# A change to a kernel

A Trainium2 kernel in raw Bass. Each change is traced through the code before it is run; then its result is given, and at the end why.

## The inputs

From the reference program:

~~~python
kernel_name = 'mk_audio_tower_d1_tok_audfeat2048_r4_aa2db9'
~~~

The reference program's inputs, by name, type and shape:

~~~text
x: float32 [64, 750, 1]
L0_tok_W: float32 [512, 128]
L0_tok_b: float32 [512]
L0_attn_Wq: float32 [512, 512]
L0_attn_Wk: float32 [512, 512]
L0_attn_Wv: float32 [512, 512]
L0_attn_Wo: float32 [512, 512]
L0_ffn_w_gate_up: float32 [4096, 512]
L0_ffn_w_down: float32 [512, 2048]
~~~

## The kernel

This version passes the check below. Parts that the changes do not touch are left out, as marked.

~~~python
from contextlib import ExitStack
import concourse.bass as bass
from concourse import mybir
F32 = mybir.dt.float32
F32R = mybir.dt.float32r
ALU = mybir.AluOpType
ACT = mybir.ActivationFunctionType
AX_X = mybir.AxisListType.X
P = 128
B, SEQ = 64, 750
PATCH, STRIDE = 128, 64
NPOS = len(range(0, SEQ - PATCH + 1, STRIDE))
TOK = NPOS * B
NT = TOK // P
D, H, HD = 512, 16, 32
KT = D // P
NG, GB, NQ = 2, 32, 4
HQ = H // NQ
DH = HQ * HD
INTER = 2048
NB = INTER // P
FW = 2 * KT * P + D
BR = 32
EPS = 1e-5
BIG = 3.4028234663852886e38
LOWEST = 2.0 ** 127
CUTS = {"ident": P, "cos": NPOS * HD, "sin": NPOS * HD, "band": NPOS * NPOS, "rank": NPOS, "batch": P, "quad": NQ,
        "quarter": P, "pick": P, "low": 1, "sign": 1, "place": 9 * HQ * NPOS}
CONSTS = sum(CUTS.values())
QUADRANTS = [[(0, n) for n in range(0, 4)], [(0, n) for n in range(4, 8)],
             [(g, n) for g in range(2) for n in (8, 9)],
             [(1, n) for n in range(0, 4)], [(1, n) for n in range(4, 8)]]
PARTS = [(0, 4), (4, 8), (8, 10)]
ROTATE = [("k", 0, 0), ("k", 0, 1), ("q", 0, 0), ("q", 0, 1), ("k", 0, 2), ("q", 0, 2)]
PROJECT = ROTATE + [(x, g, n) for x, g in (("v", 0), ("k", 1), ("q", 1), ("v", 1)) for n in range(len(PARTS))]
DRAIN = [item for item in PROJECT if item not in ROTATE]
CHUNKS = [(0, 7), (7, 9)]
TURN = [(x, n) for n in range(len(PARTS)) for x in "kq"]
NORMS = [(0, t) for t in range(NT)] + [(1, t) for t in (1, 0, 2, 4, 3)]
LN2 = {t: n for n, (ln, t) in enumerate(NORMS) if ln == 1}
WHOLE = 2
UNITS = [(0, 1, (0, 4), (7, 6, 5, 4)), (0, 0, (0, 4), (3, 2, 1, 0)), (0, 2, (0, 2), (9, 8)),
         (1, 2, (2, 4), (9, 8)), (1, 4, (0, 4), (7, 6, 5, 4)), (1, 3, (0, 4), (3, 2, 1, 0))]
VALUES = [(unit[0], i) for unit in UNITS for i in unit[3]]
WO = [1, 0, 2, 4, 3]
SOFTMAX = [(0, 0, (0, 7)), (0, 0, (7, 10)), (0, 1, (4, 10)), (0, 1, (0, 4)),
           (1, 0, (0, 10)), (1, 1, (0, 10))]
MASKED = [step for step in SOFTMAX if step[1] == 1]
MEAN_BANK, FOLD_BANK, BIAS_BANK, EMBED_BANK, SCALE_BANK = 7, 0, 7, [4, 5, 6, 1, 2], [5, 0]
PROJECT_BANK = [1, 2, 3, 5, 4, 6, 0, 1, 2, 3, 4, 5, 6, 0, 1, 7, 2, 4]
CHUNK_BANK, SCORE_BANK = [3, 4], [5, 6]
UNIT_BANK = [5, 6, 2, 3, 4, 2]
WO_BANK = {1: 3, 0: 1, 2: 7, 4: 3, 3: 7}
LN2_BANK = {1: 3, 0: 1, 2: 4, 4: 2, 3: 3}
A, Z = 0, 1
FIRST, TILES = (0, 2), (2, 3)
GATE = (((5, 0), (6, 0)), ((5, 0), (7, 0)))
UP = (((5, 2 * P), (6, 2 * P)), ((6, 0), (0, 0)))
DOWN = ((0, 1), (2, 3, 4))
SLOTS = 4
NS = 2
S0 = NB - NS
S1, S2 = 2, 11
NL = NB - S2
def slot_of(g, i):
    return next((t, q) for t, tile in enumerate(QUADRANTS) for q, item in enumerate(tile) if item == (g, i))
def part_of(i):
    return next(n for n, (a, b) in enumerate(PARTS) if a <= i < b)
def columns(unit):
    _, t, (a, b), _ = UNITS[unit]
    return slice(P * t + GB * a, P * t + GB * b)
def audio_tower(nc, patches, w_tok, w_dims, b_tok, w_k, w_q, w_v, w_o, w_ffn, consts, out):
    ctx = ExitStack()
    with ctx:
        def sb(name, shape, dt=F32, stack=ctx):
            return stack.enter_context(nc.sbuf_tensor(name, shape, dt))
        def sem(name):
            return ctx.enter_context(nc.semaphore(name))
        def f32(ap):
            return ap.bitcast(F32)
        ps = ctx.enter_context(nc.psum_tensor("ps", [P, 8, 512], F32))
# ... lines 82 to 93 left out
        gu = sb("gu", [P, 2, 3 * P])
# ... lines 95 to 121 left out
        wd = sb("wd", [P, 2, 2, D], F32R)
        hT = sb("hT", [P, 2, 2, 3 * P], F32R)
        ob = sb("ob", [P, 3, D])
# ... lines 125 to 161 left out
        gu_mm, silu_done, gu_prod, down_mm, out_sb = (
            [sem(f"{n}_{p}") for p in "ab"] for n in ("gu_mm", "silu_done", "gu_prod", "down_mm", "out_sb"))
        wgu_hi, wgu_lo, wd_hi, wd_lo, hT_hi, hT_lo = (sem(n) for n in ("wgu_hi", "wgu_lo", "wd_hi", "wd_lo", "hT_hi", "hT_lo"))
# ... lines 165 to 168 left out
        def repeated(ap, dim, n):
            ap = ap.unsqueeze(dim)
            return ap.broadcast_to([n if d == dim else size for d, size in enumerate(ap.shape)])
        def mm3(pe, dst, lhs, rhs, first, last):
            for n, (a, b) in enumerate(((0, 0), (0, 1), (1, 0))):
                ins = pe.matmul(dst, lhs[a], rhs[b], start=first and n == 0, stop=last and n == 2)
            return ins
        def rotated(eng, g, i):
            n = part_of(i) + 1
            if g:
                eng.wait_ge(turned, 2 * n)
            else:
                eng.wait_ge(key_sum, n)
                eng.wait_ge(query_sum, n)
        def values_arrived(eng, g):
            eng.wait_ge(drained, 1 + DRAIN.index(("v", g, len(PARTS) - 1)))
        def products(i):
            return prod[:, i * (i + 1) // 2:(i + 1) * (i + 2) // 2]
        def key_products(eng, g, i):
            if g:
                eng.wait_ge(pv_mm, VALUES.index((g - 1, i)) + 1)
            return eng.tensor_tensor(products(i), repeated(q_all[:, g, i], 1, i + 1), k_all[:, g, 0:i + 1], ALU.mult)
        def value_products(eng, g, i):
            return eng.tensor_tensor(products(i).rearrange("p j (h d) -> p j h d", d=HD),
                                     v_all[:, g, 0:i + 1].rearrange("p j (h d) -> p j h d", d=HD),
                                     repeated(pr[:, i, :, 0:i + 1].rearrange("p h j -> p j h"), 3, HD), ALU.mult)
        def value_number(item):
            return VALUES.index(item) + 1
        def stage_count(p, i, slot):
            before = (slot < SLOTS - 1) + p * NB // SLOTS
            return i * (16 // SLOTS) + (16 * (before + 1) - slot * (16 // SLOTS))
        def down_count(p, i, slot):
            return i * (16 // SLOTS) + (16 * (1 + p * NB // SLOTS) - slot * (16 // SLOTS))
        def gate_up_parts(i):
            if i < S0 and i % 3 == 2:
                return wd[:, :, :, :].rearrange("p r a n -> p (r a n)").rearrange("p (a n) -> p a n", a=2)
            return wgu[:, i % 3 if i < S0 else i % 2]
        def sums_landed(eng, i):
            eng.wait_ge(low_sum[i % 3], 16 * ((i - S1) // 3 + 1))
        def store(eng, t, q, buffer):
            g, i = QUADRANTS[t][q]
            eng.dma_start(out[GB * g:GB * (g + 1), i, :], ob[GB * q:GB * (q + 1), buffer, :]).then_inc(dma_out, 16)
        block = ctx.enter_context(nc.Block())
        @block.sync
        def _(sp):
            sp.dma_start(pat[:, :], patches).then_inc(dma_pat, 16)
            sp.dma_start(wtok[:, :], w_tok).then_inc(dma_tok, 16)
            sp.dma_start(bias_raw[:, :], b_tok.broadcast_to([2 * BR, D])).then_inc(dma_bias, 16)
            sp.dma_start(dims[:, :, :].rearrange("p k n -> p (k n)"), w_dims).then_inc(dma_dims, 16)
            sp.dma_start(stage[:, 0, :], w_k).then_inc(dma_stage[0], 16)
            sp.dma_start(const[:, :], consts).then_inc(dma_const, 16)
            sp.dma_start(stage[:, 1, :], w_q).then_inc(dma_stage[1], 16)
            sp.dma_start(stage[:, 2, :], w_v).then_inc(dma_stage[2], 16)
            sp.dma_start(wo[:, :, :].rearrange("p k n -> p (k n)"), w_o).then_inc(dma_wo, 16)
            def gate_up_load(i):
                slot = i % SLOTS
                sp.dma_start(stage[:, slot, 0:2 * KT * P], w_ffn[i, :, 0:2 * KT * P]).then_inc(dma_stage[slot], 16)
            def down_load(i):
                slot = i % SLOTS
                sp.dma_start(stage[:, slot, 2 * KT * P:FW], w_ffn[i, :, 2 * KT * P:FW]).then_inc(dma_down[slot], 16)
            def tile_out(p, u, quarters):
                sp.wait_ge(out_sb[p], u + 1)
                for q in quarters:
                    store(sp, FIRST[p] + u, q, u)
            def next_gate_up(i):
                if i < S1:
                    sp.wait_ge(gu_mm[A], 2 * (i + 1))
                elif i < S2:
                    sp.wait_ge(high_set, i - S1 + 1)
                    sums_landed(sp, i)
                else:
                    sp.wait_ge(wgu_lo, i - S2 + 1)
                gate_up_load((i + SLOTS) % NB)
            def next_down(i):
                if i < S0:
                    sp.wait_ge(down_mm[A], i + 1)
                else:
                    sp.wait_ge(wd_lo, i - S0 + 1)
                down_load((i + SLOTS) % NB)
            gate_up_load(3)
            down_load(3)
            for x in range(3):
                sp.wait_ge(fold_bias_mm, x + 1)
                gate_up_load(x)
                down_load(x)
# ... lines 254 to 271 left out
            with sp.Fori(0, NB // SLOTS - 1) as n:
                for u in range(SLOTS):
                    sp.wait_ge(wgu_lo, SLOTS * n + (NL + u + 1))
                    sp.dma_start(stage[:, u, 0:2 * KT * P],
                                 w_ffn[bass.ds(SLOTS * n + (SLOTS + u), 1), :, 0:2 * KT * P].rearrange("o p n -> (o p) n"))\
                      .then_inc(dma_stage[u], 16)
                    sp.wait_ge(wd_lo, SLOTS * n + (NS + u + 1))
                    sp.dma_start(stage[:, u, 2 * KT * P:FW],
                                 w_ffn[bass.ds(SLOTS * n + (SLOTS + u), 1), :, 2 * KT * P:FW].rearrange("o p n -> (o p) n"))\
                      .then_inc(dma_down[u], 16)
            for u in range(TILES[Z]):
                tile_out(Z, u, range(NQ // 2))
            sp.wait_ge(dma_out, 16 * NQ * NT)
        @block.gpsimd
        def _(pool):
            def low(dst, src, hi, done):
                pool.tensor_tensor(dst, src, f32(hi), ALU.subtract).then_inc(done, 1)
            def power(n):
                t = NORMS[n][1]
                pool.wait_ge(ln_var, n + 1)
                pool.tensor_tensor(rs0[:, t], var[:, t], neghalf[:, :], ALU.pow).then_inc(ln_pow, 1)
            def key_add(n):
                m = ROTATE.index(("k", 0, n))
                pool.wait_ge(rot_read, m + 1)
                a, b = PARTS[n]
                pool.tensor_tensor(k_all[:, 0, a:b].rearrange("p i n -> p (i n)"), by_cos[:, m % 2, 0:DH * (b - a)],
                                   by_sin[:, m % 2, 0:DH * (b - a)], ALU.add).then_inc(key_sum, 1)
            def spread_bias(x):
                pool.wait_ge(fold_bias_set, x + 1)
                for n in range(len(PARTS)):
                    pool.dma_start(spread[GB * n:GB * n + 2 * NQ, x], fold_bias[0:P:GB // 2, x]).then_inc(dma_spread[x], 16)
            def low_weights(i):
                pool.wait_ge(minus_set, i - S1 + 1)
                pool.dma_start(gate_up_parts(i)[:, 1], stage[:, i % SLOTS, 0:2 * KT * P], accum_op=ALU.add).then_inc(low_sum[i % 3], 16)
            def low_wo():
                pool.wait_ge(wo_minus, 1)
                pool.dma_start(wo_parts[:, 1], wo[:, :, :], accum_op=ALU.add).then_inc(dma_wo_low, 16)
            def lo_down(i, ring, slot):
                pool.wait_ge(wd_hi, i + (NS + 1))
                low(wd[:, ring, 1], stage[:, slot, 2 * KT * P:FW], wd[:, ring, 0], wd_lo)
            pool.memset(neghalf[:, :], -0.5).then_inc(neghalf_set, 1)
            pool.wait_ge(neghalf_set, 1)
            pool.wait_ge(neghalf_set, 1)
            for n in range(3):
                power(n)
            key_add(0)
            key_add(1)
            spread_bias(0)
            key_add(2)
            spread_bias(1)
            spread_bias(2)
            power(3)
            power(4)
            low_weights(2)
            power(LN2[1])
            low_weights(3)
            power(LN2[0])
            low_weights(4)
            low_weights(5)
            for i in range(6, S2):
                low_weights(i)
            low_wo()
            power(LN2[2])
            power(LN2[4])
            power(LN2[3])
            with pool.Fori(0, NB // SLOTS) as n:
                for u in range(SLOTS):
                    lo_down(SLOTS * n + u, u % 2, u)
        @block.scalar
        def _(act):
            def split_hi(dst, src, done):
                act.activation(dst, src, ACT.Copy).then_inc(done, 1)
            def embedded(t):
                act.wait_ge(tok_mm, t + 1)
                act.activation(h[:, t], ps[:, EMBED_BANK[t], :], ACT.Copy).then_inc(h_sb, 1)
            def folded(x):
                act.wait_ge(fold_mm, x + 1)
                act.activation(fold[:, x], ps[:, FOLD_BANK, :], ACT.Copy).then_inc(fold_sb, 1)
            def folded_bias(x):
                act.wait_ge(fold_bias_mm, x + 1)
                bank = ps[:, BIAS_BANK, 0:DH]
                split_hi(fold_hi[:, x], bank, fold_bias_hi)
                act.activation(fold_part[:, x], bank, ACT.Copy, scale=cut["low"]).then_inc(fold_bias_read, 1)
            def chunk_out(n):
                a, b = CHUNKS[n]
                rows = HQ * (b * (b + 1) - a * (a + 1)) // 2
                act.wait_ge(chunk_mm, n + 1)
                act.wait_ge(sums_set, 1)
                act.activation(sums[0:rows, n], ps[0:rows, CHUNK_BANK[n], 0:P], ACT.Copy).then_inc(chunk_sb, 1)
            def place(n):
                a, b = CHUNKS[n]
                act.wait_ge(place_mm, n + 1)
                if n == 0:
                    act.wait_ge(sums_set, 2)
                act.activation(sm[:, a:b].rearrange("p i h j -> p (i h j)"), ps[:, SCORE_BANK[n], 0:HQ * NPOS * (b - a)], ACT.Copy)\
                   .then_inc(placed, 1)
# ... lines 368 to 381 left out
            def hi_xT(n):
                t = NORMS[n][1]
                act.wait_ge(xnT_mm, n + 1 - NT)
                split_hi(xT[:, 0, :, P * t:P * (t + 1)],
                         ps[:, LN2_BANK[t], :].rearrange("p (k n) -> p k n", k=KT), xT_hi)
            def exponential(n):
                part = slice(*SOFTMAX[n][2])
                act.wait_ge(exp_in, n + 1)
                act.activation(pr[:, part], pr[:, part], ACT.Exp).then_inc(exp_out, 1)
            def hi_attn(u):
                act.wait_ge(pv_mm, VALUES.index((UNITS[u][0], UNITS[u][3][-1])) + 1)
                a, b = UNITS[u][2]
                split_hi(xT[:, 0, :, columns(u)] if u >= WHOLE else attn[:, :, columns(u)],
                         ps[:, UNIT_BANK[u], :].rearrange("p (k n) -> p k n", k=KT)[:, :, GB * a:GB * b], attn_sb)
            def minus_wo():
                act.wait_ge(dma_wo, 16)
                act.wait_ge(score_sum, NPOS)
                act.activation(wo_parts[:, 1], wo[:, :, :], ACT.Copy, scale=-1.0)
            def hi_wo():
                act.activation(wo_parts[:, 0], wo[:, :, :], ACT.Copy).then_inc(wo_minus, 1)
            def whole_tokens(t):
                act.wait_ge(xnT_mm, LN2[t] + 1 - NT)
                split_hi(xf[:, :, P * t:P * (t + 1)], ps[:, LN2_BANK[t], :].rearrange("p (k n) -> p k n", k=KT), xf_sb)
            def hi_gu(i, ring, slot):
                act.wait_ge(dma_stage[slot], stage_count(Z, i, slot))
                split_hi(wgu[:, ring, 0], stage[:, slot, 0:2 * KT * P], wgu_hi)
            def hi_whole():
                act.wait_ge(xf_sb, 2)
                split_hi(xs[:, 0], xf, xs_hi)
            def minus_weights(i):
                act.wait_ge(dma_stage[i % SLOTS], stage_count(A, i, i % SLOTS))
                if i == S1:
                    act.wait_ge(dma_spread[2], 16 * len(PARTS))
                elif i == S1 + 1:
                    act.wait_ge(tokens_mm, 1)
                elif i == S1 + 2:
                    act.wait_ge(project_mm, len(PROJECT))
                elif i > S1 + 2:
                    act.wait_ge(gu_mm[A], 2 * (i - 2))
# ... lines 421 to 423 left out
            def hi_weights(i):
                slot = i % SLOTS
                act.wait_ge(dma_stage[slot], stage_count(A, i, slot))
                act.wait_ge(gu_mm[A], 2 * (i - 2 if i < S0 else i - 1))
                split_hi(gate_up_parts(i)[:, 0], stage[:, slot, 0:2 * KT * P], wgu_hi)
            def hi_weights_down(i):
                act.wait_ge(dma_down[i % SLOTS], down_count(A, i, i % SLOTS))
                hi_down(i, i % 2, i % SLOTS)
            def hi_down(i, ring, slot):
                split_hi(wd[:, ring, 0], stage[:, slot, 2 * KT * P:FW], wd_hi)
            act.wait_ge(dma_bias, 16)
            split_hi(bias_hi[:, :], bias_raw[:, :], bias_high)
            for t in range(3):
                embedded(t)
# ... lines 438 to 469 left out
            drain(("v", 1, 0))
            def silu_gate(p, i, ring):
                (gate, at) = GATE[p][ring]
                act.wait_ge(gu_mm[p], 2 * i + (2 if p == A else 1))
                act.activation(silu[:, ring, 0:P * TILES[p]], ps[:, gate, at:at + P * TILES[p]], ACT.Silu).then_inc(silu_done[p], 1)
            def first_pass(i):
                silu_gate(A, i, i % 2)
                if i >= S0:
                    act.wait_ge(gu_prod[A], i + 1)
                    split_hi(hT[:, i % 2, 0, 0:2 * P], gu[:, i % 2, 0:2 * P], hT_hi)
            def second_pass(i, u, first=False, next_gu=True, next_down=True):
                ring = u % 2
                silu_gate(Z, i, ring)
                if next_gu:
                    act.wait_ge(gu_mm[Z], 2 * i + 2)
                    act.wait_ge(wgu_lo, i + (NL + 1))
                    hi_gu(i + 2, ring, (u + 2) % SLOTS)
                act.wait_ge(gu_prod[Z], i + 1)
                if not first:
                    act.wait_ge(down_mm[Z], i - 1)
                split_hi(hT[:, ring, 0], gu[:, ring], hT_hi)
                if next_down:
                    if not (isinstance(i, int) and i < 1):
                        act.wait_ge(down_mm[Z], i)
                        act.wait_ge(wd_lo, i + NS)
                    act.wait_ge(dma_down[(u + 1) % SLOTS], down_count(Z, i + 1, (u + 1) % SLOTS))
                    hi_down(i + 1, 1 - ring, (u + 1) % SLOTS)
            first_pass(0)
            drain(("v", 1, 1))
            first_pass(1)
            drain(("v", 1, 2))
# ... lines 501 to 516 left out
            hi_weights(13)
            minus_wo()
            first_pass(11)
            hi_wo()
            first_pass(12)
            hi_weights(14)
            hi_weights_down(14)
            first_pass(13)
            hi_weights(15)
            hi_weights_down(15)
            hi_attn(3)
            hi_attn(4)
            hi_attn(5)
            first_pass(14)
            hi_gu(0, 0, 0)
            hi_xT(LN2[2])
            hi_xT(LN2[4])
            hi_xT(LN2[3])
            first_pass(15)
            act.wait_ge(down_mm[A], NB - 1)
            act.wait_ge(dma_down[0], down_count(Z, 0, 0))
            hi_down(0, 0, 0)
            hi_gu(1, 1, 1)
            act.wait_ge(down_mm[A], NB - 1 + TILES[A])
            second_pass(0, 0, first=True)
            second_pass(1, 1, first=True)
            with act.Fori(0, NB // SLOTS - 1) as n:
                for u in range(SLOTS):
                    second_pass(SLOTS * n + (u + 2), (u + 2) % SLOTS)
            second_pass(NB - 2, 2, next_gu=False)
            second_pass(NB - 1, 3, next_gu=False, next_down=False)
            for u in range(TILES[Z]):
                act.wait_ge(out_sb[Z], u + 1)
                for q in range(NQ // 2, NQ):
                    store(act, FIRST[Z] + u, q, u)
        @block.vector
        def _(dve):
            steps = [0]
            def step(ins):
                steps[0] += 1
                ins.then_inc(dve_step, 1)
                dve.wait_ge(dve_step, steps[0])
            def statistics(n):
                ln, t = NORMS[n]
                if ln == 0:
                    dve.wait_ge(h_sb, t + 1)
                else:
                    dve.wait_ge(wo_mm, WO.index(t) + 1)
                    step(dve.tensor_tensor(h[:, t], ps[:, WO_BANK[t], :], h[:, t], ALU.add))
                step(dve.bn_stats(stats[:, t], h[:, t]))
                dve.bn_aggr(mv[:, t], stats[:, t]).then_inc(ln_mv, 1)
                dve.wait_ge(ln_mv, n + 1)
                dve.tensor_scalar(var[:, t], mv[:, t, 1:2], EPS, None, ALU.add).then_inc(ln_var, 1)
                dve.wait_ge(ln_var, n + 1)
                step(dve.tensor_scalar(half[:, t], var[:, t], -0.5, None, ALU.mult))
            def inverse_root(n):
                t = NORMS[n][1]
                dve.wait_ge(ln_pow, n + 1)
                step(dve.tensor_scalar(rs1[:, t], half[:, t], rs0[:, t], rs0[:, t], ALU.mult, ALU.mult))
                step(dve.tensor_scalar(rstd[:, t], rs1[:, t], 1.5, rs0[:, t], ALU.add, ALU.mult))
            def normalise(n):
                inverse_root(n)
                m, t = n - NT, NORMS[n][1]
                if m >= 2:
                    dve.wait_ge(xnT_mm, m - 1)
                dve.tensor_scalar(xn[:, m % 2], h[:, t], mv[:, t, 0:1], rstd[:, t],
                                  ALU.subtract, ALU.mult).then_inc(xn_ready, 1)
            def token_scale(t):
                inverse_root(t)
                dve.tensor_scalar(apart[:, t], cut["quad"], rstd[:, t], None, ALU.mult).then_inc(apart_set, 1)
            def low(n):
                t = NORMS[n][1]
                cols = slice(P * t, P * (t + 1))
                dve.wait_ge(xT_hi, n + 1 - NT - WHOLE)
                dve.tensor_tensor(xT[:, 1, :, cols], ps[:, LN2_BANK[t], :].rearrange("p (k n) -> p k n", k=KT),
                                  f32(xT[:, 0, :, cols]), ALU.subtract).then_inc(xT_lo, 1)
            def bias_join(x):
                dve.wait_ge(fold_bias_hi, x + 1)
                dve.wait_ge(fold_bias_read, x + 1)
                dve.scalar_tensor_tensor(fold_bias[:, x], f32(fold_hi[:, x]), cut["sign"], fold_part[:, x], ALU.mult, ALU.add)\
                   .then_inc(fold_bias_set, 1)
            def tables(g):
                dve.wait_ge(scale_mm, g + 1)
                dve.tensor_copy(scale[:, g], ps[:, SCALE_BANK[g], 0:NPOS]).then_inc(scale_sb, 1)
                dve.wait_ge(scale_sb, g + 1)
                for table, angle in ((tcos, "cos"), (tsin, "sin")):
                    last = dve.tensor_tensor(table[:, g], cut[angle].rearrange("p (i d) -> p i d", d=HD),
                                             repeated(scale[:, g], 2, HD), ALU.mult)
                step(last)
# ... lines 606 to 628 left out
            def turn(x, n):
                m = TURN.index((x, n))
                a, b = PARTS[n]
                dve.wait_ge(drained, 1 + DRAIN.index((x, 1, n)))
                if m >= 2:
                    dve.wait_ge(turned, m - 1)
                raw = {"k": k_all, "q": q_all}[x][:, 1, a:b].rearrange("p i n -> p (i n)")
                by, last = rotation(raw, 1, (a, b), m % 2)
                step(last)
                dve.tensor_tensor(raw, by[0], by[1], ALU.add).then_inc(turned, 1)
            def scores(g, i):
                rotated(dve, g, i)
                step(key_products(dve, g, i))
                score_reduce(i).then_inc(score_sum, 1)
            def score_reduce(i):
                return dve.tensor_reduce(sm[:, i, :, 0:i + 1].rearrange("p h j -> p j h"),
                                         products(i).rearrange("p j (h d) -> p j h d", d=HD), AX_X, ALU.add)
            def last_scores(a, b):
                return dve.tensor_reduce(sm[:, 9, :, a:b].rearrange("p h j -> p j h"),
                                         products(9)[:, a:b].rearrange("p j (h d) -> p j h d", d=HD), AX_X, ALU.add)
            def early_products(i):
                rotated(dve, 0, i)
                key_products(dve, 0, i).then_inc(product_set, 1)
            def rows(x, part):
                return x[:, slice(*part)].rearrange("p i h j -> p (i h) j")
# ... lines 654 to 679 left out
            def heavy_keys():
                flat = hvy[:, 0].rearrange("p h j -> p (h j)")
                step(dve.tensor_reduce(flat, pr[:, :, :, :].rearrange("p i h j -> p (h j) i"), AX_X, ALU.add))
                step(dve.tensor_reduce(hvm[:, 0], hvy[:, 0], AX_X, ALU.max))
                step(dve.tensor_tensor(hvy[:, 1], hvy[:, 0], repeated(hvm[:, 0], 2, NPOS), ALU.is_equal))
                step(dve.tensor_tensor(hvy[:, 0], hvy[:, 1], repeated(cut["rank"], 1, HQ), ALU.mult))
                step(dve.tensor_reduce(hvm[:, 1], hvy[:, 0], AX_X, ALU.max))
                step(dve.tensor_tensor(hvy[:, 1], hvy[:, 0], repeated(hvm[:, 1], 2, NPOS), ALU.is_equal))
                step(dve.tensor_scalar(hvy[:, 0], hvy[:, 1], 2.0, -1.0, ALU.mult, ALU.add))
                step(dve.tensor_scalar(hvy[:, 2], hvy[:, 0], BIG, None, ALU.mult))
            def mask(part):
                n = part[1] - part[0]
                band = cut["band"].rearrange("p (i j) -> p i j", j=NPOS)[:, slice(*part)]
                step(dve.tensor_tensor(keep[:, slice(*part)], repeated(hvy[:, 2], 1, n), repeated(band, 2, HQ), ALU.max))
                step(dve.tensor_tensor(rows(sm, part), rows(sm, part), rows(keep, part), ALU.min))
            def values(g, *queries):
                values_arrived(dve, g)
                for i in queries:
                    dve.wait_ge(probs, 1 + [m[0] == g and i in range(*m[2]) for m in MASKED].index(True))
                    value_products(dve, g, i).then_inc(pv_dve, 1)
# ... lines 700 to 759 left out
            def lo_gu(i, ring, slot):
                dve.wait_ge(wgu_hi, i + (NL + 1))
                dve.tensor_tensor(wgu[:, ring, 1], stage[:, slot, 0:2 * KT * P], f32(wgu[:, ring, 0]), ALU.subtract)\
                   .then_inc(wgu_lo, 1)
            def up_product(p, i, ring):
                cols = slice(0, P * TILES[p])
                (up, at) = UP[p][ring]
                if p == A and i >= 2:
                    dve.wait_ge(down_mm[A], i - 1)
                dve.wait_ge(gu_mm[p], 2 * i + 2)
                dve.wait_ge(silu_done[p], i + 1)
                dve.tensor_tensor(gu[:, ring, cols], silu[:, ring, cols], ps[:, up, at:at + P * TILES[p]], ALU.mult)\
                   .then_inc(gu_prod[p], 1)
            def low_attn(u):
                a, b = UNITS[u][2]
                dve.wait_ge(attn_sb, u + 1)
                dve.tensor_tensor(xT[:, 1, :, columns(u)], ps[:, UNIT_BANK[u], :].rearrange("p (k n) -> p k n", k=KT)[:, :, GB * a:GB * b],
                                  f32(xT[:, 0, :, columns(u)]), ALU.subtract).then_inc(attn_lo, 1)
            def low_whole():
                dve.wait_ge(xs_hi, 1)
                dve.tensor_tensor(xs[:, 1], xf, f32(xs[:, 0]), ALU.subtract).then_inc(xs_lo, 1)
            def low_weights(i):
                dve.wait_ge(wgu_hi, i - S2 + 1)
                parts = gate_up_parts(i)
                dve.tensor_tensor(parts[:, 1], stage[:, i % SLOTS, 0:2 * KT * P], f32(parts[:, 0]), ALU.subtract).then_inc(wgu_lo, 1)
            def low_weights_down(i):
                slot, ring = i % SLOTS, i % 2
                dve.wait_ge(wd_hi, i - S0 + 1)
                dve.tensor_tensor(wd[:, ring, 1], stage[:, slot, 2 * KT * P:FW], f32(wd[:, ring, 0]), ALU.subtract).then_inc(wd_lo, 1)
            def low_units(i):
                dve.wait_ge(hT_hi, i - S0 + 1)
                dve.tensor_tensor(hT[:, i % 2, 1, 0:2 * P], gu[:, i % 2, 0:2 * P], f32(hT[:, i % 2, 0, 0:2 * P]), ALU.subtract)\
                   .then_inc(hT_lo, 1)
            def first_pass(i):
                up_product(A, i, i % 2)
            def second_pass(i, u, next_gu=True):
                ring = u % 2
                up_product(Z, i, ring)
                dve.wait_ge(hT_hi, i + (NS + 1))
                dve.tensor_tensor(hT[:, ring, 1], gu[:, ring], f32(hT[:, ring, 0]), ALU.subtract).then_inc(hT_lo, 1)
                if next_gu:
                    lo_gu(i + 2, ring, (u + 2) % SLOTS)
            def tile_sum(p, u):
                dve.wait_ge(down_mm[p], NB + u)
                if p == Z and u < TILES[A]:
                    dve.wait_ge(dma_out, 16 * NQ * TILES[A])
                dve.tensor_tensor(ob[:, u], ps[:, DOWN[p][u], :], h[:, FIRST[p] + u], ALU.add).then_inc(out_sb[p], 1)
            turn("q", 0)
            first_pass(0)
            low_whole()
            first_pass(1)
            turn("k", 1)
            values(0, 9, 8)
            scores(1, 0)
# ... lines 814 to 844 left out
            first_pass(11)
            values(1, 7, 6, 5, 4)
            first_pass(12)
            values(1, 3, 2, 1, 0)
            first_pass(13)
            low_weights(14)
            low_weights_down(14)
            low_weights(15)
            low_weights_down(15)
            low_attn(3)
            low_attn(4)
            statistics(LN2[2])
            low_attn(5)
            normalise(LN2[2])
            statistics(LN2[4])
# ... lines 860 to 863 left out
            low_units(14)
            low(LN2[2])
            low(LN2[4])
            low(LN2[3])
            lo_gu(0, 0, 0)
            first_pass(15)
            low_units(15)
            lo_gu(1, 1, 1)
            for u in range(TILES[A]):
                tile_sum(A, u)
            second_pass(0, 0)
            second_pass(1, 1)
            with dve.Fori(0, NB // SLOTS - 1) as n:
                for u in range(SLOTS):
                    second_pass(SLOTS * n + (u + 2), (u + 2) % SLOTS)
            second_pass(NB - 2, 2, next_gu=False)
            second_pass(NB - 1, 3, next_gu=False)
            for u in range(TILES[Z]):
                tile_sum(Z, u)
        @block.tensor
        def _(pe):
            pe.wait_ge(average_set, 1)
            pe.wait_ge(share_set, 1)
            def embed_tokens(t):
                pe.matmul(ps[:, EMBED_BANK[t], :], pat[:, P * t:P * (t + 1)], wtok[:, :], start=True, stop=False)
            def embed_bias(t):
                pe.wait_ge(bias_low, 2)
                pe.matmul(ps[:, EMBED_BANK[t], :], share[:, :], bias[:, :], start=False, stop=True).then_inc(tok_mm, 1)
            def embed(t, last):
                read_out(*last)
                embed_tokens(t)
                embed_bias(t)
            def read_out(stage, n):
                if stage == "embedding":
                    pe.wait_ge(h_sb, n + 1)
                if stage == "fold":
                    pe.wait_ge(fold_sb, n + 1)
                if stage == "fold bias":
                    pe.wait_ge(fold_bias_read, n + 1)
                if stage == "scale":
                    pe.wait_ge(scale_sb, n + 1)
                if stage == "projection":
                    if n in ROTATE:
                        pe.wait_ge(rot_read, ROTATE.index(n) + 1)
                    else:
                        pe.wait_ge(drained, DRAIN.index(n) + 1)
                if stage == "chunk":
                    pe.wait_ge(chunk_sb, n + 1)
                if stage == "scores":
                    pe.wait_ge(placed, n + 1)
                if stage == "unit":
                    pe.wait_ge(attn_sb, n + 1)
                    if n >= WHOLE:
                        pe.wait_ge(attn_lo, n + 1 - WHOLE)
                if stage == "wo":
                    pe.wait_ge(ln_mv, LN2[n] + 1)
                if stage == "norm":
                    pe.wait_ge(xT_lo, n + 1 - NT - WHOLE)
            def average_dims():
                pe.wait_ge(dma_dims, 16)
                for k in range(KT):
                    ins = pe.matmul(ps[:, MEAN_BANK, 0:P + BR], average[:, :], dims[:, k], start=k == 0, stop=k == KT - 1)
                ins.then_inc(mean_mm, 1)
            def fold_weight(x):
                pe.wait_ge(dma_stage[x], 16)
                for k in range(KT):
                    ins = pe.matmul(ps[:, FOLD_BANK, :], centred[:, k, 0:P], stage[:, x, D * k:D * (k + 1)], start=k == 0, stop=k == KT - 1)
                ins.then_inc(fold_mm, 1)
            def fold_weight_bias(x, *chunks):
                if x:
                    read_out("fold bias", x - 1)
                for k in chunks:
                    for q in range(NQ):
                        ins = pe.matmul(ps[GB * q:GB * (q + 1), BIAS_BANK, 0:DH], centred[:, k, P:P + BR],
                                        stage[:, x, D * k + DH * q:D * k + DH * (q + 1)], start=k == 0, stop=k == KT - 1)
                if KT - 1 in chunks:
                    ins.then_inc(fold_bias_mm, 1)
# ... lines 941 to 954 left out
            def project_bias(item):
                x, g, n = item
                x, (a, b) = "kqv".index(x), PARTS[n]
                dst = ps[:, PROJECT_BANK[PROJECT.index(item)], 0:DH * (b - a)].rearrange("p (i n) -> p i n", n=DH)
                pe.wait_ge(quarter_set, 1)
                pe.wait_ge(fold_bias_set, x + 1)
                pe.matmul(dst, quarter[:, :], repeated(fold_bias[:, x], 1, b - a), start=False, stop=True).then_inc(project_mm, 1)
            def project(item, last=None):
                project_tokens(item, last)
                project_bias(item)
            def project_biases(x, g):
                m = "kqv".index(x)
                pe.wait_ge(pick_set, 1)
                pe.wait_ge(dma_spread[m], 16 * len(PARTS))
                for n, (a, b) in enumerate(PARTS):
                    rows = slice(GB * n, GB * n + 2 * NQ)
                    dst = ps[:, PROJECT_BANK[PROJECT.index((x, g, n))], 0:DH * (b - a)].rearrange("p (i n) -> p i n", n=DH)
                    pe.matmul(dst, pick[rows, :], repeated(spread[rows, m], 1, b - a), start=False, stop=True).then_inc(project_mm, 1)
            def project_parts(x, g, *last):
                for n in range(len(PARTS)):
                    project_tokens((x, g, n), last[n])
                project_biases(x, g)
            def score_sums(n, last):
                a, b = CHUNKS[n]
                rows = HQ * (b * (b + 1) - a * (a + 1)) // 2
                pairs = prod[:, a * (a + 1) // 2:b * (b + 1) // 2].rearrange("p j (h d) -> p (j h) d", d=HD)
                read_out(*last)
                pe.wait_ge(product_set, b)
                for d in range(HD):
                    ins = pe.matmul(ps[0:rows, CHUNK_BANK[n], 0:P], pairs[:, :, d], cut["ident"],
                                    is_transpose=True, start=d == 0, stop=d == HD - 1)
                ins.then_inc(chunk_mm, 1)
            def score_place(n, last):
                a, b = CHUNKS[n]
                rows = HQ * (b * (b + 1) - a * (a + 1)) // 2
                read_out(*last)
                pe.wait_ge(chunk_sb, n + 1)
                pe.matmul(ps[:, SCORE_BANK[n], 0:HQ * NPOS * (b - a)], sums[0:rows + 1, n],
                          cut["place"][0:rows + 1, HQ * NPOS * a:HQ * NPOS * b], start=True, stop=True).then_inc(place_mm, 1)
            def spread_scale(g):
                for at, cols in ((0, apart[:, 0:3]),) if g == 0 else ((0, apart[:, 3:5]), (8, apart[:, 2, 2:4])):
                    if len(cols.shape) == 3:
                        cols = cols.rearrange("p t q -> p (t q)")
                    ins = pe.matmul(ps[:, SCALE_BANK[g], at:at + cols.shape[1]], cut["batch"], cols, start=at == 0, stop=at == 8 or g == 0)
                ins.then_inc(scale_mm, 1)
            def transposes(n, last):
                m, t = n - NT, NORMS[n][1]
                pe.wait_ge(xn_ready, m + 1)
                read_out(*last)
                for k in range(KT):
                    ins = pe.transpose(ps[:, LN2_BANK[t], P * k:P * (k + 1)], xn[:, m % 2, P * k:P * (k + 1)], cut["ident"])
                ins.then_inc(xnT_mm, 1)
            def value_sums(u, last):
                g, t, (a, b), queries = UNITS[u]
                read_out(*last)
                for i in queries:
                    pe.wait_ge(pv_dve, value_number((g, i)))
                    dst = ps[:, UNIT_BANK[u], :].rearrange("p (k q b) -> p k q b", k=KT, q=NQ)[:, :, QUADRANTS[t].index((g, i))]
                    for j in range(i + 1):
                        ins = pe.matmul(dst, products(i)[:, j], cut["ident"], start=j == 0, stop=j == i, is_transpose=True)
                    ins.then_inc(pv_mm, 1)
# ... lines 1016 to 1111 left out
                        ins = pe.matmul(ps[:, bank, at + a:at + b], stage[:, slot, w:w + P], xf[:, k, a:b],
                                        start=k == 0, stop=k == KT - 1)
                    if 0 in tiles:
                        ins.then_inc(gu_mm[A], 1)
            def down_whole(i):
                last = i == NB - 1
                if i >= S0:
                    pe.wait_ge(hT_lo, i - S0 + 1)
                    pe.wait_ge(wd_lo, i - S0 + 1)
                else:
                    pe.wait_ge(dma_down[i % SLOTS], down_count(A, i, i % SLOTS))
                    pe.wait_ge(gu_prod[A], i + 1)
                for u in range(TILES[A]):
                    if i >= S0:
                        ins = mm3(pe, ps[:, DOWN[A][u], :], [hT[:, i % 2, n, P * u:P * (u + 1)] for n in range(2)],
                                  [wd[:, i % 2, n] for n in range(2)], False, last)
                    else:
                        ins = pe.matmul(ps[:, DOWN[A][u], :], gu[:, i % 2, P * u:P * (u + 1)], stage[:, i % SLOTS, 2 * KT * P:FW],
                                        start=i == 0, stop=False)
                    if last:
                        ins.then_inc(down_mm[A], 1)
                if not last:
                    ins.then_inc(down_mm[A], 1)
            def first_pass(i):
                pe.wait_ge(gu_prod[A], i - 1)
                gate_up_whole(i, 0, 1)
                down_whole(i - 1)
            def gate_up(i, ring):
                pe.wait_ge(wgu_lo, i + (NL + 1))
                for up, (bank, col) in enumerate((GATE[Z][ring], UP[Z][ring])):
                    if up and isinstance(i, int) and i == 1:
                        pe.wait_ge(out_sb[A], 1)
                    for k in range(KT):
                        w = D * up + P * k
                        ins = mm3(pe, ps[:, bank, col:col + P * TILES[Z]], [wgu[:, ring, a, w:w + P] for a in range(2)],
                                  [xT[:, a, k, P * FIRST[Z]:TOK] for a in range(2)], k == 0, k == KT - 1)
                    ins.then_inc(gu_mm[Z], 1)
            def down(i, ring, first=False, last=False):
                pe.wait_ge(hT_lo, i + (NS + 1))
                pe.wait_ge(wd_lo, i + (NS + 1))
                for u in range(TILES[Z]):
                    ins = mm3(pe, ps[:, DOWN[Z][u], :], [hT[:, ring, a, P * u:P * (u + 1)] for a in range(2)],
                              [wd[:, ring, a] for a in range(2)], first, last)
                    if last:
                        ins.then_inc(down_mm[Z], 1)
                if not last:
                    ins.then_inc(down_mm[Z], 1)
            transposes(LN2[1], ("wo", 1))
            read_out("projection", ("q", 1, 1))
            pe.wait_ge(apart_set, NT)
            spread_scale(1)
            pe.wait_ge(xf_sb, 1)
# ... lines 1164 to 1182 left out
            project_out(3, 6, ("wo", 2))
            pe.wait_ge(gu_prod[A], NB - 3)
            gate_up_whole(NB - 2, 0, 1)
            transposes(LN2[2], ("unit", 4))
            down_whole(NB - 3)
            transposes(LN2[4], ("unit", 5))
            transposes(LN2[3], ("wo", 4))
            pe.wait_ge(gu_prod[A], NB - 2)
            gate_up_whole(NB - 1, 0, 1)
            down_whole(NB - 2)
            read_out("norm", LN2[3])
            pe.wait_ge(gu_prod[A], NB)
            gate_up(0, 0)
            down_whole(NB - 1)
# ... lines 1197 to 1206 left out
def lay_out(x, L0_tok_W, L0_tok_b, L0_attn_Wq, L0_attn_Wk, L0_attn_Wv, L0_attn_Wo, L0_ffn_w_gate_up, L0_ffn_w_down):
# ... lines 1208 to 1211 left out
    def k_major(w):
        w = np.asarray(w)
        return w.T.reshape(-1, P, w.shape[0]).transpose(1, 0, 2)
# ... lines 1215 to 1228 left out
    tables = {"ident": np.eye(P), "cos": np.tile((cos * root).reshape(-1), (P, 1)), "sin": np.tile((sin * root).reshape(-1), (P, 1)),
              "band": np.tile(band, (P, 1)), "rank": np.tile(NPOS - pos, (P, 1)),
# ... lines 1231 to 1247 left out
def kernel(**inputs):
# ... lines 1249 to 1253 left out
    args = [nc.dram_tensor(n, a.shape, F32, kind="ExternalInput").ap() for n, a in arrays.items()]
    out = nc.dram_tensor("out", (B, NPOS, D), F32, kind="ExternalOutput").ap()
# ... lines 1256 to 1259 left out
~~~

## The check

Each version is built for the chip and then run in the instruction-level simulator with its race detector on. The run must end, and the outputs must be finite and agree with the reference within bounds. A version can fail by a data race, a semaphore race, a deadlock, NaN or inf, wrong values, a read of memory that it has not written, or a refusal by the build. The simulator fills memory that was never written with NaN and refuses most reads of bytes that still belong to an earlier tile.

## Change 1, to the kernel above

~~~diff
--- before.py
+++ after.py
@@ -53,6 +53,7 @@
 WO_BANK = {1: 3, 0: 1, 2: 7, 4: 3, 3: 7}
 LN2_BANK = {1: 3, 0: 1, 2: 4, 4: 2, 3: 3}
 A, Z = 0, 1
+HALVES = (slice(0, D // 2), slice(D // 2, D))
 FIRST, TILES = (0, 2), (2, 3)
 GATE = (((5, 0), (6, 0)), ((5, 0), (7, 0)))
 UP = (((5, 2 * P), (6, 2 * P)), ((6, 0), (0, 0)))
@@ -62,6 +63,8 @@
 S0 = NB - NS
 S1, S2 = 2, 11
 NL = NB - S2
+SD = 13
+ND = NB - SD
 def slot_of(g, i):
     return next((t, q) for t, tile in enumerate(QUADRANTS) for q, item in enumerate(tile) if item == (g, i))
 def part_of(i):
@@ -205,9 +208,15 @@
             return wgu[:, i % 3 if i < S0 else i % 2]
         def sums_landed(eng, i):
             eng.wait_ge(low_sum[i % 3], 16 * ((i - S1) // 3 + 1))
-        def store(eng, t, q, buffer):
+        def store(eng, t, q, buffer, cols=slice(0, D)):
             g, i = QUADRANTS[t][q]
-            eng.dma_start(out[GB * g:GB * (g + 1), i, :], ob[GB * q:GB * (q + 1), buffer, :]).then_inc(dma_out, 16)
+            eng.dma_start(out[GB * g:GB * (g + 1), i, cols], ob[GB * q:GB * (q + 1), buffer, cols]).then_inc(dma_out, 16)
+        def last_stores(eng, quarters):
+            u = TILES[Z] - 1
+            for n, cols in enumerate(HALVES):
+                eng.wait_ge(out_sb[Z], u + n + 1)
+                for q in quarters:
+                    store(eng, FIRST[Z] + u, q, u, cols)
         block = ctx.enter_context(nc.Block())
         @block.sync
         def _(sp):
@@ -240,10 +249,10 @@
                     sp.wait_ge(wgu_lo, i - S2 + 1)
                 gate_up_load((i + SLOTS) % NB)
             def next_down(i):
-                if i < S0:
+                if i < SD:
                     sp.wait_ge(down_mm[A], i + 1)
                 else:
-                    sp.wait_ge(wd_lo, i - S0 + 1)
+                    sp.wait_ge(wd_lo, i - SD + 1)
                 down_load((i + SLOTS) % NB)
             gate_up_load(3)
             down_load(3)
@@ -275,13 +284,14 @@
                     sp.dma_start(stage[:, u, 0:2 * KT * P],
                                  w_ffn[bass.ds(SLOTS * n + (SLOTS + u), 1), :, 0:2 * KT * P].rearrange("o p n -> (o p) n"))\
                       .then_inc(dma_stage[u], 16)
-                    sp.wait_ge(wd_lo, SLOTS * n + (NS + u + 1))
+                    sp.wait_ge(wd_lo, SLOTS * n + (ND + u + 1))
                     sp.dma_start(stage[:, u, 2 * KT * P:FW],
                                  w_ffn[bass.ds(SLOTS * n + (SLOTS + u), 1), :, 2 * KT * P:FW].rearrange("o p n -> (o p) n"))\
                       .then_inc(dma_down[u], 16)
-            for u in range(TILES[Z]):
+            for u in range(TILES[Z] - 1):
                 tile_out(Z, u, range(NQ // 2))
-            sp.wait_ge(dma_out, 16 * NQ * NT)
+            last_stores(sp, range(NQ // 2))
+            sp.wait_ge(dma_out, 16 * NQ * (NT + 1))
         @block.gpsimd
         def _(pool):
             def low(dst, src, hi, done):
@@ -307,7 +317,7 @@
                 pool.wait_ge(wo_minus, 1)
                 pool.dma_start(wo_parts[:, 1], wo[:, :, :], accum_op=ALU.add).then_inc(dma_wo_low, 16)
             def lo_down(i, ring, slot):
-                pool.wait_ge(wd_hi, i + (NS + 1))
+                pool.wait_ge(wd_hi, i + (ND + 1))
                 low(wd[:, ring, 1], stage[:, slot, 2 * KT * P:FW], wd[:, ring, 0], wd_lo)
             pool.memset(neghalf[:, :], -0.5).then_inc(neghalf_set, 1)
             pool.wait_ge(neghalf_set, 1)
@@ -428,6 +438,8 @@
                 split_hi(gate_up_parts(i)[:, 0], stage[:, slot, 0:2 * KT * P], wgu_hi)
             def hi_weights_down(i):
                 act.wait_ge(dma_down[i % SLOTS], down_count(A, i, i % SLOTS))
+                if i == SD + 2:
+                    act.wait_ge(down_mm[A], SD + 1)
                 hi_down(i, i % 2, i % SLOTS)
             def hi_down(i, ring, slot):
                 split_hi(wd[:, ring, 0], stage[:, slot, 2 * KT * P:FW], wd_hi)
@@ -474,9 +486,11 @@
                 act.activation(silu[:, ring, 0:P * TILES[p]], ps[:, gate, at:at + P * TILES[p]], ACT.Silu).then_inc(silu_done[p], 1)
             def first_pass(i):
                 silu_gate(A, i, i % 2)
-                if i >= S0:
-                    act.wait_ge(gu_prod[A], i + 1)
-                    split_hi(hT[:, i % 2, 0, 0:2 * P], gu[:, i % 2, 0:2 * P], hT_hi)
+                if i >= SD:
+                    hi_units(i)
+            def hi_units(i):
+                act.wait_ge(gu_prod[A], i + 1)
+                split_hi(hT[:, i % 2, 0, 0:2 * P], gu[:, i % 2, 0:2 * P], hT_hi)
             def second_pass(i, u, first=False, next_gu=True, next_down=True):
                 ring = u % 2
                 silu_gate(Z, i, ring)
@@ -491,7 +505,7 @@
                 if next_down:
                     if not (isinstance(i, int) and i < 1):
                         act.wait_ge(down_mm[Z], i)
-                        act.wait_ge(wd_lo, i + NS)
+                        act.wait_ge(wd_lo, i + ND)
                     act.wait_ge(dma_down[(u + 1) % SLOTS], down_count(Z, i + 1, (u + 1) % SLOTS))
                     hi_down(i + 1, 1 - ring, (u + 1) % SLOTS)
             first_pass(0)
@@ -520,18 +534,20 @@
             hi_wo()
             first_pass(12)
             hi_weights(14)
-            hi_weights_down(14)
+            hi_weights_down(13)
             first_pass(13)
             hi_weights(15)
-            hi_weights_down(15)
+            hi_weights_down(14)
             hi_attn(3)
             hi_attn(4)
             hi_attn(5)
-            first_pass(14)
+            silu_gate(A, 14, 0)
             hi_gu(0, 0, 0)
+            hi_units(14)
             hi_xT(LN2[2])
             hi_xT(LN2[4])
             hi_xT(LN2[3])
+            hi_weights_down(15)
             first_pass(15)
             act.wait_ge(down_mm[A], NB - 1)
             act.wait_ge(dma_down[0], down_count(Z, 0, 0))
@@ -545,10 +561,11 @@
                     second_pass(SLOTS * n + (u + 2), (u + 2) % SLOTS)
             second_pass(NB - 2, 2, next_gu=False)
             second_pass(NB - 1, 3, next_gu=False, next_down=False)
-            for u in range(TILES[Z]):
+            for u in range(TILES[Z] - 1):
                 act.wait_ge(out_sb[Z], u + 1)
                 for q in range(NQ // 2, NQ):
                     store(act, FIRST[Z] + u, q, u)
+            last_stores(act, range(NQ // 2, NQ))
         @block.vector
         def _(dve):
             steps = [0]
@@ -784,10 +801,10 @@
                 dve.tensor_tensor(parts[:, 1], stage[:, i % SLOTS, 0:2 * KT * P], f32(parts[:, 0]), ALU.subtract).then_inc(wgu_lo, 1)
             def low_weights_down(i):
                 slot, ring = i % SLOTS, i % 2
-                dve.wait_ge(wd_hi, i - S0 + 1)
+                dve.wait_ge(wd_hi, i - SD + 1)
                 dve.tensor_tensor(wd[:, ring, 1], stage[:, slot, 2 * KT * P:FW], f32(wd[:, ring, 0]), ALU.subtract).then_inc(wd_lo, 1)
             def low_units(i):
-                dve.wait_ge(hT_hi, i - S0 + 1)
+                dve.wait_ge(hT_hi, i - SD + 1)
                 dve.tensor_tensor(hT[:, i % 2, 1, 0:2 * P], gu[:, i % 2, 0:2 * P], f32(hT[:, i % 2, 0, 0:2 * P]), ALU.subtract)\
                    .then_inc(hT_lo, 1)
             def first_pass(i):
@@ -795,7 +812,7 @@
             def second_pass(i, u, next_gu=True):
                 ring = u % 2
                 up_product(Z, i, ring)
-                dve.wait_ge(hT_hi, i + (NS + 1))
+                dve.wait_ge(hT_hi, i + (ND + 1))
                 dve.tensor_tensor(hT[:, ring, 1], gu[:, ring], f32(hT[:, ring, 0]), ALU.subtract).then_inc(hT_lo, 1)
                 if next_gu:
                     lo_gu(i + 2, ring, (u + 2) % SLOTS)
@@ -804,6 +821,10 @@
                 if p == Z and u < TILES[A]:
                     dve.wait_ge(dma_out, 16 * NQ * TILES[A])
                 dve.tensor_tensor(ob[:, u], ps[:, DOWN[p][u], :], h[:, FIRST[p] + u], ALU.add).then_inc(out_sb[p], 1)
+            def half_sum(u, n):
+                cols = HALVES[n]
+                dve.wait_ge(down_mm[Z], NB + u + n)
+                dve.tensor_tensor(ob[:, u, cols], ps[:, DOWN[Z][u], cols], h[:, FIRST[Z] + u, cols], ALU.add).then_inc(out_sb[Z], 1)
             turn("q", 0)
             first_pass(0)
             low_whole()
@@ -848,9 +869,10 @@
             values(1, 3, 2, 1, 0)
             first_pass(13)
             low_weights(14)
+            low_weights_down(13)
+            low_units(13)
+            low_weights(15)
             low_weights_down(14)
-            low_weights(15)
-            low_weights_down(15)
             low_attn(3)
             low_attn(4)
             statistics(LN2[2])
@@ -867,6 +889,7 @@
             low(LN2[3])
             lo_gu(0, 0, 0)
             first_pass(15)
+            low_weights_down(15)
             low_units(15)
             lo_gu(1, 1, 1)
             for u in range(TILES[A]):
@@ -878,8 +901,10 @@
                     second_pass(SLOTS * n + (u + 2), (u + 2) % SLOTS)
             second_pass(NB - 2, 2, next_gu=False)
             second_pass(NB - 1, 3, next_gu=False)
-            for u in range(TILES[Z]):
+            for u in range(TILES[Z] - 1):
                 tile_sum(Z, u)
+            for n in range(len(HALVES)):
+                half_sum(TILES[Z] - 1, n)
         @block.tensor
         def _(pe):
             pe.wait_ge(average_set, 1)
@@ -1115,14 +1140,14 @@
                         ins.then_inc(gu_mm[A], 1)
             def down_whole(i):
                 last = i == NB - 1
-                if i >= S0:
-                    pe.wait_ge(hT_lo, i - S0 + 1)
-                    pe.wait_ge(wd_lo, i - S0 + 1)
+                if i >= SD:
+                    pe.wait_ge(hT_lo, i - SD + 1)
+                    pe.wait_ge(wd_lo, i - SD + 1)
                 else:
                     pe.wait_ge(dma_down[i % SLOTS], down_count(A, i, i % SLOTS))
                     pe.wait_ge(gu_prod[A], i + 1)
                 for u in range(TILES[A]):
-                    if i >= S0:
+                    if i >= SD:
                         ins = mm3(pe, ps[:, DOWN[A][u], :], [hT[:, i % 2, n, P * u:P * (u + 1)] for n in range(2)],
                                   [wd[:, i % 2, n] for n in range(2)], False, last)
                     else:
@@ -1147,14 +1172,20 @@
                                   [xT[:, a, k, P * FIRST[Z]:TOK] for a in range(2)], k == 0, k == KT - 1)
                     ins.then_inc(gu_mm[Z], 1)
             def down(i, ring, first=False, last=False):
-                pe.wait_ge(hT_lo, i + (NS + 1))
-                pe.wait_ge(wd_lo, i + (NS + 1))
-                for u in range(TILES[Z]):
+                pe.wait_ge(hT_lo, i + (ND + 1))
+                pe.wait_ge(wd_lo, i + (ND + 1))
+                for u in range(TILES[Z] - last):
                     ins = mm3(pe, ps[:, DOWN[Z][u], :], [hT[:, ring, a, P * u:P * (u + 1)] for a in range(2)],
                               [wd[:, ring, a] for a in range(2)], first, last)
                     if last:
                         ins.then_inc(down_mm[Z], 1)
-                if not last:
+                if last:
+                    u = TILES[Z] - 1
+                    for cols in HALVES:
+                        ins = mm3(pe, ps[:, DOWN[Z][u], cols], [hT[:, ring, a, P * u:P * (u + 1)] for a in range(2)],
+                                  [wd[:, ring, a, cols] for a in range(2)], first, last)
+                        ins.then_inc(down_mm[Z], 1)
+                else:
                     ins.then_inc(down_mm[Z], 1)
             transposes(LN2[1], ("wo", 1))
             read_out("projection", ("q", 1, 1))
~~~

### Trace

1. The hunks, in order.
- Names: adds `HALVES` (columns 0:256 and 256:512), `SD = 13`, `ND = 3`.
- `store` takes columns. `last_stores` sends tile u=2 in halves, on `out_sb[Z]` and `dma_out`.
- SP `next_down`: switch point 14 becomes 13, on `wd_lo`, and the loop offset becomes ND. The final `dma_out` total changes.
- Pool `lo_down`: `wd_hi` offset becomes ND.
- ACT: extra wait in `hi_weights_down(15)`. `hi_units` is split out. The down splits are now 13, 14, 15, with 15 placed after `hi_xT`. Buffers: `wd`, `hT`.
- DVE: offsets for `wd_hi` and `hT_hi`; `half_sum` reads PSUM bank 4. Order becomes `low_weights_down(13)`, `low_units(13)`, `low_weights(15)`, `low_weights_down(14)`, and `low_weights_down(15)` moves after `first_pass(15)`.
- PE: `down_whole` uses split operands from 13. The last `down` writes bank 4 in two halves.

2. Final stores. Pass A makes 2 tiles x 4 = 8 stores. Pass Z makes 8 for u=0,1 and 2 x 4 = 8 for the halves. The total is 24 x 16 = 384, and `16 * NQ * (NT + 1)` = 16·4·6 = 384. `out_sb[Z]` reaches 1, 2, 3, 4, and `last_stores` waits 3 and 4. Each half is stored after its own sum.

3. Does `wd` hold gate/up parts when `hi_weights_down(13)` writes ring 1? `gate_up_parts(11)` is the last user, since 11%3 = 2 and 14 is not below S0. ACT runs `hi_weights(14)` first, which waits `gu_mm[A]` >= 2·13 = 26, so gate/up 11 and 12 have finished. The load wait is `down_count(A, 13, 1)` = 52+16-4 = 64, the fourth load of slot 1. Ring 0 for 14 is free by the same 26.

4. Ring 1 for 15: `act.wait_ge(down_mm[A], SD + 1)` is 14, met once `down_whole(13)` has finished. Ring 0 for Z 0: `down_mm[A]` >= 15, after `down_whole(14)`. Ring 1 for Z 1: ACT has passed the wait for 17. The `wd` data is protected.

5. `hT`: 13 goes to ring 1, 14 to ring 0, 15 to ring 1. Does `hi_units(15)` overwrite ring 1 while PE still reads 13? ACT has already waited `down_mm[A]` >= 14, which closes it. `low_units(13)` waits `hT_hi` >= 1, and `down_whole(13)` waits `hT_lo` >= 1 and `wd_lo` >= 1. The operand is written before it is read, and `start=False` continues the group begun at i=0.

6. Does the new order deadlock? `hi_weights_down(15)` needs `down_whole(13)`. PE issues it between the transposes and needs only `low_units(13)` and `low_weights_down(13)`, both early on DVE. ACT's `hi_gu(0, 0, 0)` still follows `silu_gate(A, 14, 0)`, which waits `gu_mm[A]` >= 30. `hi_units(14)` waits on `gu_prod[A]` = 15, from DVE's `first_pass(14)` in unprinted lines. No cycle appears in the printed lines; some of the SP order is left out.

7. Who increments `wd_lo`? DVE does for 13, 14, 15 (values 1, 2, 3). Pool does for Z 0 onwards through `low(..., wd_lo)` (4, 5, ...). The two engines share the semaphore, so Pool's first increment must come after DVE's third. Pool's gate is `pool.wait_ge(wd_hi, i + (ND + 1))`, which is 4 at i=0. The fourth `wd_hi` comes from ACT's `hi_down(0, 0, 0)`.

8. What stands before that `hi_down`? ACT passes `hi_weights_down(15)` (`wd_hi` = 3), then `first_pass(15)` with `gu_prod[A]` >= 16, then `act.wait_ge(down_mm[A], NB - 1)` = 15 and `dma_down[0]` >= 80.
- `gu_prod[A]` = 16 is DVE's `up_product(A, 15)`. DVE's `low_weights_down(15)` comes after it.
- `down_mm[A]` = 15 needs `down_whole(14)`, which waits `hT_lo` >= 2 and `wd_lo` >= 2. Both precede `low_weights_down(15)` on DVE.
- The 80 on `dma_down[0]` is `next_down(12)`, gated by `down_mm[A]` >= 13.

Nothing here follows the third DVE increment. Before the change, `low_weights_down(15)` stood ahead of `low_units(14)`, and `down_whole(14)` waited for that unit, so DVE's last `wd_lo` increment was ordered before Pool's first. Moving the call removed that chain.

9. Which waits suffer? `down_whole(15)` waits `wd_lo` >= 15-13+1 = 3, and SP's `next_down(15)` waits `wd_lo` >= 3 as well. Two DVE increments plus Pool's first also make 3. For PE, `hT_lo` >= 3 comes from `low_units(15)`, behind the subtraction on the FIFO Vector queue, so its operand is mostly covered. SP has no such cover: it may refill `stage` slot 3 while DVE still reads it. In usual timing DVE finishes first, because ACT still has `hi_units(15)` and `hi_down(0)` to run, but no wait enforces that. This is a semaphore race.

10. The last `down`. `down_mm[Z]` is 15 after i=14. Then u=0 gives 16, u=1 gives 17, half 0 gives 18 and half 1 gives 19. `half_sum(2, 0)` waits 16+2+0 = 18 and reads `ps[:, 4, 0:256]`. PE then writes `ps[:, 4, 256:512]` with three matmuls, ordered against nothing on DVE. The bytes are disjoint but the bank and all four quadrants are the same. The Trainium skill's PSUM page says a TensorE write beside a VectorE access to one bank and quadrant collides even at disjoint columns. By contrast, pass A's `silu_gate` waits `2 * i + 2` where gate and up share bank 5. This is a second fault, later in the run.

11. Other counts. Z `hT_hi` and `hT_lo` start at 4 after three in pass A. `second_pass` on ACT waits `wd_lo` >= i+3, which is Z i-1. SP's loop waits `wd_lo` >= 4n+u+4, which is Z 4n+u. These agree. Column slices of `wd` and `ob` are legal operands.

12. Weighing. Two faults were traced: the unordered DVE and Pool increments of `wd_lo` around the value 3, at the end of the first pass, and the bank 4 overlap of PE and DVE at the very end. The semaphore fault is met first and follows from the dependency structure on any schedule. The forecast is a failure reported as a semaphore race, with the PSUM bank conflict as the alternative.

Verdict before the run: it fails with a semaphore race (chance of passing: 10 in 100).

### Result

The version failed with a semaphore race.

~~~text
SemaphoreRace: Pool (I-310) increments semaphore 178:wd_lo from 3 to 4 and is not ordered after SP (I-144)'s wait for it >= 3, which can be met by DVE (I-1358) (incremented it to 3) and also by this update: on hardware the wait may pass after either.
~~~

## Why change 1 failed

Another version passed the same check. Against the failing version (the hunks that bear on the fault; 7 others are left out):

~~~diff
--- before.py
+++ after.py
@@ -551,8 +543,9 @@
             first_pass(15)
             act.wait_ge(down_mm[A], NB - 1)
             act.wait_ge(dma_down[0], down_count(Z, 0, 0))
+            hi_gu(1, 1, 1)
+            act.wait_ge(wd_lo, ND)
             hi_down(0, 0, 0)
-            hi_gu(1, 1, 1)
             act.wait_ge(down_mm[A], NB - 1 + TILES[A])
             second_pass(0, 0, first=True)
             second_pass(1, 1, first=True)
~~~

The rule comes from the message and the repair: an increment that could itself satisfy a wait must be ordered behind that wait, or behind the increment meant to satisfy it. `wd_lo` gets 1, 2, 3 from DVE's `low_weights_down` of 13, 14, 15, and 4 from Pool's first `lo_down`. Pool waits `wd_hi` >= 4, which ACT's `hi_down(0, 0, 0)` supplies. ACT gets there after `gu_prod[A]` = 16, `down_mm[A]` = 15 and `dma_down[0]` = 80. None of these follows DVE's third increment, because `low_weights_down(15)` now stands after `first_pass(15)`. So DVE's second increment plus Pool's first could also make 3. SP's wait is likely the one in `next_down(15)`, whose call is left out.

In the passing kernel `low_weights_down(15)` preceded `low_units(14)`, which `down_whole(14)` needed before `down_mm[A]` reached 15.

The repair's `act.wait_ge(wd_lo, ND)` before `hi_down(0, 0, 0)` puts Pool's increment behind DVE's third. That is a real cure. `hi_gu(1, 1, 1)` moves ahead of the wait, and ACT works meanwhile.

A chip could be harmed: engines synchronise only through semaphores, by the Trainium skill's overview, so SP could refill the down part of `stage` slot 3 while DVE still reads it. Usual timing makes this improbable; not run.

The trace in hindsight. The forecast was right. Steps 7 and 8 decided it: they found the two engines incrementing `wd_lo`, listed ACT's gates before `hi_down(0, 0, 0)`, and named the lost chain through `low_units(14)`. Step 9 named SP's wait for 3, which matches the message. Step 6 left part of the SP order and DVE's `first_pass(14)` to unprinted lines, and step 9's timing remark is an estimate.

The second fault, step 10's overlap in bank 4, is not settled by the result, since the run stopped earlier. The kernel before the change does not have it: `down` finishes all of bank 4 at `down_mm[Z]` = 18, and `tile_sum(Z, 2)` waits 16 + 2 = 18.

To carry over. When a change moves one engine's last increment of a semaphore that a second engine then continues, check that the second engine's first increment is still ordered behind it, or behind every wait that counts it, not just that the counts add up.
